# A change to a kernel

A Trainium2 kernel in raw Bass for eight cores. Each change is traced through the code before it is run; then its result is given, and at the end why.

## The inputs

From the reference program:

~~~python
kernel_name = 'mk_seq_postln_d1_jaxref_1024_d42590'
def setup_inputs(seed: int = 0):
    np.random.seed(seed)
    _w = jnp.asarray
    def _L0_attn_setup():
        import jax, jax.numpy as jnp
        import numpy as np
        NUM_HEADS = 16
        NEG = -1000000000.0
        def _split_heads(t, h):
            *lead, s, hd = t.shape
            return jnp.swapaxes(t.reshape(*lead, s, h, hd // h), -3, -2)
        key = jax.random.key(seed)
        ks = jax.random.split(key, 5)
        B, S, D = (4, 2048, 1024)
        scale = 1.0 / np.sqrt(D)
        return {'x': jax.random.normal(ks[0], (B, S, D), dtype=jnp.float32), 'WQ': jax.random.normal(ks[1], (D, D), dtype=jnp.float32) * scale, 'WK': jax.random.normal(ks[2], (D, D), dtype=jnp.float32) * scale, 'WV': jax.random.normal(ks[3], (D, D), dtype=jnp.float32) * scale, 'WO': jax.random.normal(ks[4], (D, D), dtype=jnp.float32) * scale}
    _L0_attn_in = _L0_attn_setup()
    def _L0_ffn_setup():
        import jax, jax.numpy as jnp
        import numpy as np
        EPS_RMS = 1e-06
        EPS_ACT = 1e-05
        def simple_rms_norm(x):
            ms = jnp.mean(jnp.square(x), axis=-1, keepdims=True)
            return x * jax.lax.rsqrt(ms + EPS_RMS)
        def activation_quant(x):
            absmax = jnp.max(jnp.abs(jax.lax.stop_gradient(x)), axis=-1, keepdims=True)
            scale = 127.0 / jnp.clip(absmax, EPS_ACT, None)
            q = jnp.clip(jnp.round(x * scale), -128.0, 127.0) / scale
            return x + jax.lax.stop_gradient(q - x)
        key = jax.random.key(seed)
        k1, k2, k3 = jax.random.split(key, 3)
        B, S, D_IN, D_OUT = (8, 8192, 1024, 1024)
        x = jax.random.normal(k1, (B, S, D_IN), dtype=jnp.float32)
        w_int8 = jax.random.randint(k2, (D_OUT, D_IN), -128, 128, dtype=jnp.int32)
        weight_scale = jnp.float32(127.0 / 0.06)
        bias = jax.random.normal(k3, (D_OUT,), dtype=jnp.float32) * 0.01
        return {'x': x, 'w_int8': w_int8, 'weight_scale': weight_scale, 'bias': bias}
    _L0_ffn_in = _L0_ffn_setup()
    _d = {
        "L0_attn_x": _L0_attn_in["x"],
        "L0_attn_WQ": _L0_attn_in["WQ"],
        "L0_attn_WK": _L0_attn_in["WK"],
        "L0_attn_WV": _L0_attn_in["WV"],
        "L0_attn_WO": _L0_attn_in["WO"],
        "L0_ffn_w_int8": _L0_ffn_in["w_int8"],
        "L0_ffn_weight_scale": _L0_ffn_in["weight_scale"],
        "L0_ffn_bias": _L0_ffn_in["bias"],
    }
    _x0 = _d["L0_attn_x"]
    _d["L0_attn_x"] = jax.random.normal(jax.random.fold_in(jax.random.key(seed), 1), (16, 2048, 1024), dtype=_x0.dtype)
    del _x0
    return _d
~~~

## The kernel

This version passes the check below.

~~~python
import numpy as np
from contextlib import ExitStack
import concourse.bass as bass
import concourse.mybir as mybir
from concourse.bass_utils import run_bass_kernel_spmd
F32 = mybir.dt.float32
F16 = mybir.dt.float16
BF16 = mybir.dt.bfloat16
I32 = mybir.dt.int32
AF = mybir.ActivationFunctionType
ALU = mybir.AluOpType
AX = mybir.AxisListType
NCORE = 8
BPC = 2
S = 2048
D = 1024
EXP_SHIFT = -15.0
RNE = 1536.0
NCH = 8
NZ = 4
VS = 66
BASE = 16512
SIZES = (("wq", 16384), ("wk", 16384), ("wv", 16384), ("wo", 16384),
         ("w8", 16384), ("kt", 32768), ("vx", 33792), ("xt", 8192),
         ("qo", 16384), ("pt", 8192), ("os", 2048), ("z", 4096 * NZ),
         ("q16", 2048), ("qt8", 4096), ("bias", 4096), ("mask", 256),
         ("iot", 512), ("sm", 1024))
OFF = {}
_o = BASE
for _n, _s in SIZES:
    OFF[_n] = _o
    _o += _s
assert _o <= 229344, _o
class Filler:
    def __init__(self, name, ns, ready, pieces, done):
        self.name = name
        self.ns = ns
        self.ready = ready
        self.pieces = pieces
        self.done = done
def build_nc():
    nc = bass.Bass("TRN2", target_bir_lowering=False)
    x_h = nc.dram_tensor("x", [BPC, S, D], F32, kind="ExternalInput")
    xt_h = nc.dram_tensor("xt", [BPC, D, S], F32, kind="ExternalInput")
    wq_h = nc.dram_tensor("wqt", [D, D], F32, kind="ExternalInput")
    wk_h = nc.dram_tensor("wkt", [D, D], F32, kind="ExternalInput")
    wv_h = nc.dram_tensor("wvt", [D, D], F32, kind="ExternalInput")
    wo_h = nc.dram_tensor("wot", [D, D], F32, kind="ExternalInput")
    w8_h = nc.dram_tensor("w8t", [D, D], I32, kind="ExternalInput")
    ws_h = nc.dram_tensor("wsc", [1, 1], F32, kind="ExternalInput")
    bias_h = nc.dram_tensor("bias", [1, D], F32, kind="ExternalInput")
    y_h = nc.dram_tensor("y", [BPC, S, D], F32, kind="ExternalOutput")
    with ExitStack() as ctx:
        e = ctx.enter_context
        def at(name, shape, dtype, key, skip=0):
            return nc.alloc_sbuf_tensor_at(name, shape, dtype,
                                           offset=OFF[key] + skip)
        WQ = at("WQ", [128, 8192], BF16, "wq")
        WK = at("WK", [128, 8192], BF16, "wk")
        WV = at("WV", [128, 8192], BF16, "wv")
        WO = at("WO", [128, 8192], BF16, "wo")
        W8 = at("W8", [128, 8192], BF16, "w8")
        KT = at("KT", [128, 16384], BF16, "kt")
        VX = at("VX", [128, 16 * 16 * VS], BF16, "vx")
        XT0 = at("XT0", [128, 4096], BF16, "vx", 12 * 16 * VS * 2)
        XT1 = at("XT1", [128, 4096], BF16, "xt")
        QO = at("QO", [128, 8192], BF16, "qo")
        PT = at("PT", [128, 4096], BF16, "pt")
        OS = at("OS", [128, 1024], BF16, "os")
        Z = at("Z", [128, NZ * 1024], F32, "z")
        Q16 = at("Q16", [128, 1024], F16, "q16")
        QB = at("QB", [128, 1024], BF16, "q16")
        O6 = at("O6", [128, 1024], BF16, "q16")
        QT8 = at("QT8", [128, 2048], BF16, "qt8")
        BIAS = at("BIAS", [128, 1024], F32, "bias")
        MASK = at("MASK", [128, 128], BF16, "mask")
        IOT = at("IOT", [128, 128], I32, "iot")
        SM = at("SM", [128, 256], F32, "sm")
        EB = SM[:, 160:161]
        WS127 = SM[:, 161:162]
        WSB = SM[:, 162:163]
        NHALF = SM[:, 164:166]
        RINV = SM[:, 168:184]
        ps = e(nc.psum_tensor("ps", [128, 4096], F32))
        sem = {k: e(nc.semaphore("sem_" + k)) for k in
               ("t", "v", "s", "m", "x0a", "x0b", "xt", "xv", "wo", "w8", "cb", "bi")}
        for j in range(4):
            sem["wk%d" % j] = e(nc.semaphore("sem_wk%d" % j))
            sem["wq%d" % j] = e(nc.semaphore("sem_wq%d" % j))
        for j in range(2):
            sem["wv%d" % j] = e(nc.semaphore("sem_wv%d" % j))
        for j in range(8):
            sem["ot%d" % j] = e(nc.semaphore("sem_ot%d" % j))
        sem["tr"] = e(nc.semaphore("sem_tr"))
        for j in range(NZ):
            sem["xl%d" % j] = e(nc.semaphore("sem_xl%d" % j))
            sem["ys%d" % j] = e(nc.semaphore("sem_ys%d" % j))
        block = e(nc.Block())
        ops = {k: [] for k in ("t", "v", "s", "g", "y")}
        count = {k: 0 for k in sem}
        known = {k: {} for k in ops}
        def emit(engine, fn):
            ops[engine].append(fn)
        def bump(key, n=1):
            count[key] += n
            return (key, count[key])
        def wait(engine, *toks):
            for key, val in toks:
                if known[engine].get(key, 0) >= val:
                    continue
                known[engine][key] = val
                emit(engine, lambda eng, s=sem[key], val=val:
                     eng.wait_ge(s, val))
        def ap(t, off, *dims):
            return bass.AP(t, off, [list(d) for d in dims])
        def wslice(w_h, W, c0, c1, key):
            def f(eng):
                src = ap(w_h, c0, (D, 128), (128 * D, 8), (1, c1 - c0))
                dst = ap(W, c0, (8192, 128), (1024, 8), (1, c1 - c0))
                eng.dma_start(dst, src).then_inc(sem[key], 16)
            emit("g", f)
            return bump(key, 16)
        def xt_load(dst_t, g, k0, k1, key):
            b, qc = g // 4, g % 4
            def f(eng):
                src = ap(xt_h, b * D * S + k0 * 128 * S + qc * 512,
                         (S, 128), (128 * S, k1 - k0), (1, 512))
                dst = ap(dst_t, k0 * 512, (4096, 128), (512, k1 - k0),
                         (1, 512))
                eng.dma_start(dst, src).then_inc(sem[key], 16)
            emit("g", f)
            return bump(key, 16)
        tok_xt = {}
        tok_w = {}
        x0a = xt_load(XT0, 0, 0, 4, "x0a")
        tok_w["k", 0] = wslice(wk_h, WK, 0, 256, "wk0")
        x0b = xt_load(XT0, 0, 4, 8, "x0b")
        tok_w["q", 0] = wslice(wq_h, WQ, 0, 256, "wq0")
        tok_xt[0] = (x0a, x0b)
        for j in range(1, 4):
            tok_w["k", j] = wslice(wk_h, WK, 256 * j, 256 * j + 256,
                                   "wk%d" % j)
            tok_w["q", j] = wslice(wq_h, WQ, 256 * j, 256 * j + 256,
                                   "wq%d" % j)
        for j in range(2):
            tok_w["v", j] = wslice(wv_h, WV, 512 * j, 512 * j + 512,
                                   "wv%d" % j)
        tok_xt[1] = (xt_load(XT1, 1, 0, 8, "xt"),)
        tok_w["o"] = wslice(wo_h, WO, 0, 1024, "wo")
        tok_w["8"] = wslice(w8_h, W8, 0, 1024, "w8")
        def f(eng):
            eng.iota(IOT[:, :], [[1, 128]],
                     channel_multiplier=-1).then_inc(sem["m"], 1)
        emit("g", f)
        tok_iota = bump("m")
        def f(eng):
            eng.dma_start(WSB, ap(ws_h, 0, (0, 128), (1, 1))
                          ).then_inc(sem["cb"], 16)
        emit("y", f)
        tok_cb = bump("cb", 16)
        def f(eng):
            eng.memset(EB, EXP_SHIFT)
            eng.memset(NHALF, -0.5)
            eng.memset(ap(VX, 64, (256 * VS, 128), (VS, 12 * 16), (1, 1)),
                       1.0).then_inc(sem["v"], 1)
        emit("v", f)
        tok_const = bump("v")
        wait("v", tok_cb, tok_iota)
        def f(eng):
            eng.tensor_single_scalar(MASK[:, :], IOT[:, :], 0.0, ALU.is_ge)
            eng.tensor_scalar(WS127, WSB, 1.0 / 127.0, None,
                              ALU.mult).then_inc(sem["v"], 1)
        consts_fn = f
        ops["v"], vhead = [], ops["v"]
        st = {"now": 0.0, "debt": 0.0, "evac": 0, "open": None, "dve": 0.0,
              "hold": 0.0}
        timed = []
        bg = []
        def later(ns, fn):
            timed.append((st["now"] + ns, len(timed), fn))
        def spend(ns):
            st["now"] += ns
            while True:
                due = [x for x in timed if x[0] <= st["now"]]
                if not due:
                    break
                x = min(due)
                timed.remove(x)
                x[2]()
            while (bg and st["now"] >= st["hold"]
                   and (st["dve"] <= st["now"] or len(bg) > 12)):
                cost, fn = bg.pop(0)
                dve_load(cost)
                fn()
        def dve_load(ns):
            st["dve"] = max(st["dve"], st["now"] - 800.0) + ns
        bank_free = {0: (), 1: ()}
        bank_time = {0: -1.0, 1: -1.0}
        main = []
        def bank_of(n):
            return ps[:, 3072 + n * 512:3072 + n * 512 + 512]
        def take(lst):
            for k, fl in enumerate(lst):
                if fl.ready():
                    return lst.pop(k)
            return None
        def open_bank(fl):
            n = min((0, 1), key=lambda k: bank_time[k])
            wait("t", *bank_free[n])
            return [fl, n, list(fl.pieces(n))]
        def issue(cur):
            fl, n, pieces = cur
            ns, fn = pieces.pop(0)
            fn()
            st["now"] += ns
            if not pieces:
                bank_free[n] = (fl.done(n),)
                bank_time[n] = st["now"]
                if cur is st["open"]:
                    st["open"] = None
            spend(0.0)
            return ns
        def step():
            if st["open"] is None:
                fl = take(main)
                if fl is None:
                    return 0.0
                st["open"] = open_bank(fl)
            return issue(st["open"])
        def fill(budget):
            st["debt"] += budget
            while st["debt"] > 200.0:
                ns = step()
                if ns == 0.0:
                    st["debt"] = 0.0
                    break
                st["debt"] -= ns
        def left():
            n = sum(fl.ns for fl in main)
            if st["open"] is not None:
                n += sum(p[0] for p in st["open"][2])
            return n
        def force(name):
            if st["open"] is not None and st["open"][0].name == name:
                while st["open"] is not None:
                    step()
            for fl in main:
                if fl.name == name:
                    main.remove(fl)
                    cur = open_bank(fl)
                    while cur[2]:
                        issue(cur)
                    return
        def eight(n, lhs, rhs, toks):
            out = bank_of(n)
            def piece(p):
                def go():
                    if p == 0:
                        wait("t", *toks())
                    def f(eng):
                        for kk in (2 * p, 2 * p + 1):
                            mm = eng.matmul(out, lhs(kk), rhs(kk),
                                            start=(kk == 0), stop=(kk == 7),
                                            skip_group_check=True)
                        if p == 3:
                            mm.then_inc(sem["t"], 1)
                    emit("t", f)
                    if p == 3:
                        bump("t")
                return go
            return [(432.0, piece(p)) for p in range(4)]
        def t_tok():
            return ("t", count["t"])
        def evac_engine(g):
            qc = g % 4
            st["evac"] += 1
            i = st["evac"]
            if g < 0:
                return "s" if i % 2 else "v"
            if qc == 0:
                return "s"
            if qc == 1:
                return "s" if i % 2 else "v"
            return "v"
        def copy_out(engine, dst, src, key):
            if engine == "s":
                emit("s", lambda eng: eng.copy(dst, src).then_inc(
                    sem["s"], 1))
            else:
                dve_load(750.0)
                emit("v", lambda eng: eng.tensor_copy(dst, src).then_inc(
                    sem["v"], 1))
            return bump(engine)
        tok_q, tok_k, tok_v = {}, {}, {}
        state = {"g": -1}
        in_v = (0, 2, 5)
        def xt_of(g):
            return XT0 if g in in_v else XT1
        def proj_filler(which, g, i):
            W = WQ if which == "q" else WK
            X = xt_of(g)
            def pieces(n):
                return eight(
                    n,
                    lambda kk: W[:, kk * 1024 + i * 128:
                                 kk * 1024 + i * 128 + 128],
                    lambda kk: X[:, kk * 512:kk * 512 + 512],
                    lambda: (tok_w[which, i // 2],) + tok_xt[g])
            def done(n):
                en = evac_engine(state["g"])
                if which == "q":
                    sl = (g * 8 + i) % 16
                    dst = QO[:, sl * 512:sl * 512 + 512]
                else:
                    c0 = i * 2048 + (g % 4) * 512
                    dst = KT[:, c0:c0 + 512]
                wait(en, t_tok())
                tok = copy_out(en, dst, bank_of(n), en)
                (tok_q if which == "q" else tok_k)[g, i] = tok
                proj_left[g] -= 1
                if proj_left[g] == 0:
                    later(2500.0, lambda: next_xt(g, t))
                t = t_tok()
                return tok
            def ready():
                if g not in xt_there:
                    return False
                if which == "q" and g >= 2:
                    return wo_left.get(g - 2, 8) == 0
                if which == "k" and g == 4:
                    return state["s_done"].get(3, -1) >= i
                return True
            return Filler((which, g, i), 1728.0, ready, pieces, done)
        def v_filler(g, r, dc):
            X = xt_of(g)
            def pieces(n):
                return eight(
                    n,
                    lambda kk: X[:, kk * 512 + r * 128:
                                 kk * 512 + r * 128 + 128],
                    lambda kk: WV[:, kk * 1024 + dc * 512:
                                  kk * 1024 + dc * 512 + 512],
                    lambda: (tok_w["v", dc],) + tok_xt[g])
            def done(n):
                en = evac_engine(state["g"])
                row = (g % 4) * 4 + r
                dst = ap(VX, row * 16 * VS + dc * 8 * VS, (256 * VS, 128),
                         (VS, 8), (1, 64))
                src = ap(ps, 3072 + n * 512, (4096, 128), (64, 8),
                         (1, 64))
                wait(en, t_tok())
                tok = copy_out(en, dst, src, en)
                tok_v[g, r, dc] = tok
                proj_left[g] -= 1
                t = t_tok()
                if proj_left[g] == 0:
                    later(2500.0, lambda: next_xt(g, t))
                return tok
            def ready():
                if g not in xt_there:
                    return False
                if g == 4:
                    return state["o_done"].get(3, -1) >= dc * 4 + 3
                return True
            return Filler(("v", g, r, dc), 1728.0, ready, pieces, done)
        proj_left = {g: 24 for g in range(NCH)}
        xt_there = {0, 1}
        def next_xt(g, t):
            if g in (2, 5):
                wait("v", t)
                emit("v", lambda eng: eng.memset(
                    ap(VX, 12 * 16 * VS + 64, (256 * VS, 128),
                       (VS, 4 * 16), (1, 1)), 1.0).then_inc(sem["v"], 1))
                tok_ones[g // 4] = bump("v")
            nxt = {0: 2, 1: 3, 3: 4, 4: 6, 6: 7}.get(g)
            if nxt is not None:
                wait("g", t)
                tok_xt[nxt] = (xt_load(xt_of(nxt), nxt, 0, 8,
                                       "xv" if nxt in in_v else "xt"),)
                later(12000.0, lambda: xt_there.add(nxt))
        tok_ones = {}
        def xt5_load(t):
            wait("g", t)
            tok_xt[5] = (xt_load(XT0, 5, 0, 8, "xv"),)
            later(12000.0, lambda: xt_there.add(5))
        subs = [(g, 0, 4) for g in range(NCH - 1)]
        subs += [(NCH - 1, 0, 2), (NCH - 1, 2, 1), (NCH - 1, 3, 1)]
        units = []
        for su, (g, q0, nq) in enumerate(subs):
            first_k = 4 * (g % 4) + q0
            for hp in range(8):
                if nq == 4:
                    kinds = ["d0", "d1", "d2"] + list(range(first_k))
                elif nq == 2:
                    kinds = ["e"] + list(range(0, first_k, 2))
                else:
                    kinds = ["f"] + list(range(first_k % 4, first_k, 4))
                for kd in kinds:
                    units.append((su, hp, kd))
        tok_exp, tok_pv, tok_mask = {}, {}, {}
        tok_oe, tok_ot = {}, {}
        def s_matmuls(u):
            su, hp, kd = units[u]
            g, q0, nq = subs[su]
            k0 = 4 * (g % 4) + q0
            if nq == 1:
                keys = ([k0] + list(range(k0 % 4)) if kd == "f"
                        else list(range(kd, kd + 4)))
                return [(k, j * 128, q0 * 128, 128)
                        for j, k in enumerate(keys)]
            if nq == 2:
                if kd == "e":
                    return [(k0, 0, q0 * 128, 256),
                            (k0 + 1, 256, q0 * 128 + 128, 128)]
                return [(kd, 0, q0 * 128, 256), (kd + 1, 256, q0 * 128, 256)]
            if kd == "d0":
                return [(k0, 0, 0, 512)]
            if kd == "d1":
                return [(k0 + 1, 128, 128, 384), (k0 + 3, 0, 384, 128)]
            if kd == "d2":
                return [(k0 + 2, 256, 256, 256)]
            return [(kd, 0, 0, 512)]
        def emit_s(u):
            su, hp, kd = units[u]
            g = subs[su][0]
            b = g // 4
            if u >= 2:
                st["now"] = max(st["now"], exp_end[u - 2] + 100.0)
            force(("q", g, hp))
            force(("k", g, hp))
            mm = s_matmuls(u)
            wait("t", tok_q[g, hp],
                 *[tok_k[b * 4 + k // 4, hp] for k, _, _, _ in mm])
            if u >= 2:
                wait("t", tok_exp[u - 2])
            else:
                wait("t", tok_const)
            sl = (g * 8 + hp) % 16
            def f(eng):
                for k, c0, q0, n in mm:
                    for s_ in range(2):
                        p0 = 64 * s_
                        last = eng.matmul(
                            ps[:, (u % 2) * 1024 + s_ * 512 + c0:
                               (u % 2) * 1024 + s_ * 512 + c0 + n],
                            KT[p0:p0 + 64, hp * 2048 + k * 128:
                               hp * 2048 + k * 128 + 128],
                            QO[p0:p0 + 64, sl * 512 + q0:
                               sl * 512 + q0 + n],
                            start=True, stop=True, skip_group_check=True)
                last.then_inc(sem["t"], 1)
            emit("t", f)
            tok = bump("t")
            if u + 1 == len(units) or units[u + 1][1] != hp:
                state["s_done"][su] = hp
            wait("s", tok)
            if u >= 4:
                wait("s", tok_pv[u - 4])
            elif u == 0:
                wait("s", tok_const)
            pt0 = (u % 4) * 1024
            s0 = (u % 2) * 1024
            if kd in ("d2", "e", "f"):
                c0, nc_ = {"d2": (256, 256), "e": (0, 384),
                           "f": (0, 128 * len(mm))}[kd]
                dst = ap(PT, pt0 + c0, (4096, 128), (512, 2), (1, nc_))
                src = ap(ps, s0 + c0, (4096, 128), (512, 2), (1, nc_))
            else:
                dst = PT[:, pt0:pt0 + 1024]
                src = ps[:, s0:s0 + 1024]
            emit("s", lambda eng: eng.activation(
                dst, src, AF.Exp, bias=EB, scale=0.125
            ).then_inc(sem["s"], 1))
            tok_exp[u] = bump("s")
            cols = sum(n for _, _, _, n in mm)
            exp_end[u] = (max(exp_end.get(u - 1, 0.0), st["now"] + 600.0)
                          + 60.0 + 1.97 * cols)
            if kd in ("d0", "d1", "d2", "e", "f"):
                wait("g", tok_exp[u], tok_consts2[0])
                m0, step_, nb = {"d0": (0, 128, 1), "d1": (0, 128, 2),
                                 "d2": (256, 128, 1), "e": (0, 256, 2),
                                 "f": (0, 128, 1)}[kd]
                blk = ap(PT, pt0 + m0, (4096, 128), (512, 2), (step_, nb),
                         (1, 128))
                msk = ap(MASK, 0, (128, 128), (0, 2), (0, nb), (1, 128))
                emit("g", lambda eng: eng.tensor_tensor(
                    blk, blk, msk, ALU.mult).then_inc(sem["m"], 1))
                tok_mask[u] = bump("m")
            spend(100.0 + 216.0)
        def pv_lists(u):
            su, hp, kd = units[u]
            g, q0, nq = subs[su]
            k0 = 4 * (g % 4) + q0
            if kd == "e":
                return [(k0, 1, 128)], [(k0, 0, 0), (k0 + 1, 1, 256)]
            if nq == 1:
                if kd == "f":
                    return ([(k, 0, 128 + k * 128) for k in range(k0 % 4)],
                            [(k0, 0, 0)])
                return [(kd + j, 0, j * 128) for j in range(4)], []
            if nq == 2:
                return [(kd + j, q, j * 256 + q * 128)
                        for j in range(2) for q in range(2)], []
            if kd == "d0":
                return [(k0, q, q * 128) for q in (1, 2, 3)], [(k0, 0, 0)]
            if kd == "d1":
                return ([(k0 + 1, 2, 256), (k0 + 1, 3, 384)],
                        [(k0 + 1, 1, 128), (k0 + 3, 3, 0)])
            if kd == "d2":
                return [(k0 + 2, 3, 384)], [(k0 + 2, 2, 256)]
            return [(kd, q, q * 128) for q in range(4)], []
        pv_count = {}
        exp_end = {}
        def o_place(su, hp):
            nq = subs[su][2]
            if nq == 4:
                return 2048, 512, False
            return 2048 + ((su * 8 + hp) % 2) * 512, nq * 65, True
        def emit_pv(u, items, last_of_unit):
            su, hp, kd = units[u]
            g, q0, nq = subs[su]
            b = g // 4
            if not items:
                return
            n0 = pv_count.get((su, hp), 0)
            pv_count[su, hp] = n0 + len(items)
            first_k = 4 * (g % 4) + q0
            total = first_k * nq + nq * (nq + 1) // 2
            i = su * 8 + hp
            if n0 == 0 and i:
                back = 2 if nq < 4 and subs[(i - 2) // 8][2] < 4 else 1
                wait("t", tok_oe[(i - back) // 8, (i - back) % 8])
            o_at, o_head, one = o_place(su, hp)
            wait("t", tok_exp[u])
            for k, _, _ in items:
                key = (b * 4 + k // 4, k % 4, hp // 4)
                force(("v",) + key)
                wait("t", tok_v[key])
                if k >= 12:
                    wait("t", tok_ones[b])
            pt0 = (u % 4) * 1024
            items = list(items)
            def f(eng):
                for j, (k, q, c0) in enumerate(items):
                    for s_ in range(2):
                        h = hp * 2 + s_
                        last = eng.matmul(
                            ps[:, o_at + s_ * o_head + q * 65:
                               o_at + s_ * o_head + q * 65 + 65],
                            PT[:, pt0 + s_ * 512 + c0:
                               pt0 + s_ * 512 + c0 + 128],
                            VX[:, (k * 16 + h) * VS:(k * 16 + h) * VS + 65],
                            start=(n0 + j == 0 and not (one and s_)),
                            stop=(n0 + j == total - 1
                                  and not (one and not s_)),
                            skip_group_check=True)
                last.then_inc(sem["t"], 1)
            emit("t", f)
            tok = bump("t")
            if last_of_unit:
                tok_pv[u] = tok
            if pv_count[su, hp] == total:
                st["hold"] = 0.0
                o_out(su, hp)
            elif total - pv_count[su, hp] <= 4:
                st["hold"] = st["now"] + 2000.0
            spend(60.0 * len(items))
        def o_out(su, hp):
            g, q0, nq = subs[su]
            i = su * 8 + hp
            state["o_done"][su] = hp
            if (g, hp) == (3, 7):
                pv_end = t_tok()
                later(2000.0, lambda: xt5_load(pv_end))
            wait("v", t_tok())
            if su:
                wait("v", tok_ot[(i - 2) // 8, (i - 2) % 8])
            out, o_row, o0 = OS, 1024, (i % 2) * 512
            if su == 0 and i >= 2:
                out, o_row, o0 = ((O6, 1024, (i - 2) * 512) if i < 4 else
                                  (QT8, 2048, (i - 4) * 512))
            r0 = 168 + (i % 2) * 8
            o_at, o_head, _ = o_place(su, hp)
            def f(eng):
                eng.reciprocal(ap(SM, r0, (256, 128), (4, 2), (1, nq)),
                               ap(ps, o_at + 64, (4096, 128), (o_head, 2),
                                  (65, nq)))
                eng.drain()
                eng.tensor_tensor(
                    ap(out, o0, (o_row, 128), (64, 2), (128, nq), (1, 64)),
                    ap(ps, o_at, (4096, 128), (o_head, 2), (65, nq), (1, 64)),
                    ap(SM, r0, (256, 128), (4, 2), (1, nq), (0, 64)),
                    ALU.mult).then_inc(sem["v"], 1)
            emit("v", f)
            dve_load(350.0 + 160.0 * nq)
            tok_oe[su, hp] = bump("v")
            wait("y", tok_oe[su, hp])
            c0 = ((g * 8 + hp) % 16) * 512 + q0 * 128
            key = "ot%d" % (i % 2 if i >= 8 else i)
            emit("y", lambda eng: eng.dma_start_transpose(
                ap(QO, c0, (8192, 128), (128, nq), (1, 128)),
                out[:, o0:o0 + nq * 128]).then_inc(sem[key], 16))
            tok_ot[su, hp] = bump(key, 16)
            if hp == 7:
                later(5500.0 if su < len(subs) - 1 else 3800.0, lambda: state["ot_all"].add(su))
        tok_x, tok_store, tok_sm, tok_q16, tok_qt8 = {}, {}, {}, {}, {}
        tok_sm2, tok_out = {}, {}
        tflag = {"qt8": set(), "resid": set()}
        wo_left = {}
        def zt(n, c0=0, c1=1024):
            z0 = (n % NZ) * 1024
            return Z[:, z0 + c0:z0 + c1]
        def sm(n, c0, c1):
            s0 = (n % 4) * 40
            return SM[:, s0 + c0:s0 + c1]
        def rows(t_h, n, c0=0, c1=D):
            g, r = n // 4, n % 4
            return ap(t_h, (g // 4) * S * D + ((g % 4) * 512 + r * 128) * D
                      + c0, (D, 128), (1, c1 - c0))
        def x_load(n):
            if n >= 4 * NCH:
                return
            if n >= NZ:
                wait("y", tok_store[n - NZ])
            key = "xl%d" % (n % NZ)
            emit("y", lambda eng: eng.dma_start(
                zt(n), rows(x_h, n)).then_inc(sem[key], 16))
            tok_x[n] = bump(key, 16)
        def wo_filler(n, dc):
            g, r = n // 4, n % 4
            su = g if g < NCH - 1 else g + max(0, r - 1)
            def pieces(m):
                return eight(
                    m,
                    lambda kk: QO[:, ((g * 8 + kk) % 16) * 512 + r * 128:
                                  ((g * 8 + kk) % 16) * 512 + r * 128 + 128],
                    lambda kk: WO[:, kk * 1024 + dc * 512:
                                  kk * 1024 + dc * 512 + 512],
                    lambda: (tok_w["o"],) + tuple(tok_ot[su, h]
                                                  for h in range(8)))
            def done(m):
                wo_left[g] = wo_left.get(g, 8) - 1
                wait("v", t_tok(), tok_x[n])
                dve_load(750.0)
                z = zt(n, dc * 512, dc * 512 + 512)
                emit("v", lambda eng: eng.scalar_tensor_tensor(
                    z, bank_of(m), 1.0, z, ALU.mult, ALU.add
                ).then_inc(sem["v"], 1))
                tok = bump("v")
                z_half(n, dc)
                if dc == 1:
                    z_stats(n)
                return tok
            return Filler(("wo", n, dc), 1728.0,
                          lambda: su in state["ot_all"] and n in tok_x,
                          pieces, done)
        def z_half(n, j):
            z = zt(n, j * 512, j * 512 + 512)
            def stats(eng):
                eng.drain()
                eng.bn_stats(sm(n, 16 + 6 * j, 22 + 6 * j), z)
            def high(eng):
                eng.tensor_reduce(sm(n, 2 + j, 3 + j), z, AX.X, ALU.max)
            def low(eng):
                eng.tensor_reduce(sm(n, 4 + j, 5 + j), z, AX.X, ALU.min)
            for f in (stats, high, low):
                bg.append((690.0, lambda f=f: emit("v", f)))
        def z_stats(n):
            def col(j):
                return sm(n, j, j + 1)
            def f(eng):
                eng.drain()
                eng.bn_aggr(sm(n, 0, 2), sm(n, 16, 28))
                eng.tensor_tensor(col(2), col(2), col(3), ALU.max)
                eng.tensor_tensor(col(4), col(4), col(5), ALU.min)
                eng.drain()
                eng.tensor_scalar(col(30), col(1), 1e-5, None, ALU.add)
                eng.tensor_scalar(col(31), col(1), 1.0 + 1e-6, 1e-11,
                                  ALU.mult, ALU.add)
                eng.tensor_scalar(col(12), col(0), -1.0, None, ALU.mult)
                eng.tensor_scalar(col(8), col(2), col(0), None,
                                  ALU.subtract)
                eng.tensor_scalar(col(4), col(4), col(0), -1.0,
                                  ALU.subtract, ALU.mult)
                eng.drain()
                eng.tensor_tensor(col(9), col(8), col(4),
                                  ALU.max).then_inc(sem["v"], 1)
            def go():
                emit("v", f)
                wait("g", bump("v"))
                emit("g", lambda eng: eng.tensor_tensor(
                    sm(n, 6, 8), sm(n, 30, 32), NHALF, ALU.pow).then_inc(
                        sem["m"], 1))
                tok = bump("m")
                later(1500.0, lambda: bg.insert(0, (1200.0,
                                                    lambda: scales(n, tok))))
            bg.append((1200.0, go))
        def scales(n, tok):
            def col(j):
                return sm(n, j, j + 1)
            wait("v", tok)
            def f(eng):
                eng.tensor_scalar(col(10), col(9), col(7), 1e-5,
                                  ALU.mult, ALU.max)
                eng.drain()
                eng.reciprocal(col(11), col(10))
                eng.tensor_scalar(col(15), col(10), WS127, None, ALU.mult)
                eng.drain()
                eng.tensor_scalar(col(13), col(11), col(7), 127.0,
                                  ALU.mult, ALU.mult)
                eng.drain()
                eng.tensor_scalar(col(14), col(13), col(12), RNE,
                                  ALU.mult, ALU.add).then_inc(sem["v"], 1)
            emit("v", f)
            tok_sm[n] = bump("v")
            later(1500.0, lambda: quant(n))
        def quant(n):
            if n and n - 1 not in tok_qt8:
                later(300.0, lambda: quant(n))
                return
            wait("s", tok_sm[n])
            if n:
                wait("s", tok_qt8[n - 1])
            emit("s", lambda eng: eng.activation(
                Q16[:, :], zt(n), AF.Identity, bias=sm(n, 14, 15),
                scale=sm(n, 13, 14)).then_inc(sem["s"], 1))
            tok_q16[n] = bump("s")
            def integers():
                wait("v", tok_q16[n])
                emit("v", lambda eng: eng.tensor_scalar(
                    QB[:, :], Q16[:, :], -RNE, None, ALU.add).then_inc(
                        sem["v"], 1))
                turn(n, bump("v"))
            later(2200.0, lambda: bg.insert(0, (400.0, integers)))
            def resid(j):
                wait("v", tok_q16[n], tok_bias)
                z = zt(n, j * 512, j * 512 + 512)
                emit("v", lambda eng: eng.scalar_tensor_tensor(
                    z, z, sm(n, 6, 7), BIAS[:, j * 512:j * 512 + 512],
                    ALU.mult, ALU.add))
                if j == 1:
                    tflag["resid"].add(n)
            def queue_resid():
                bg.append((750.0, lambda: resid(0)))
                bg.append((750.0, lambda: resid(1)))
            later(2500.0, queue_resid)
        def turn(n, tok):
            if n >= 2 and n - 2 not in tok_ffn:
                later(300.0, lambda: turn(n, tok))
                return
            wait("y", tok)
            if n >= 2:
                wait("y", tok_ffn[n - 2])
            t0 = (n % 2) * 1024
            emit("y", lambda eng: eng.dma_start_transpose(
                ap(QT8, t0, (2048, 128), (128, 8), (1, 128)),
                QB[:, :]).then_inc(sem["tr"], 16))
            tok_qt8[n] = bump("tr", 16)
            later(4000.0, lambda: tflag["qt8"].add(n))
        tok_ffn = {}
        def ffn_filler(n, dc):
            def pieces(m):
                return eight(
                    m,
                    lambda kk: QT8[:, (n % 2) * 1024 + kk * 128:
                                   (n % 2) * 1024 + kk * 128 + 128],
                    lambda kk: W8[:, kk * 1024 + dc * 512:
                                  kk * 1024 + dc * 512 + 512],
                    lambda: (tok_w["8"], tok_qt8[n]))
            def done(m):
                if dc == 1:
                    tok_ffn[n] = t_tok()
                wait("v", t_tok(), tok_sm[n])
                dve_load(800.0)
                z = zt(n, dc * 512, dc * 512 + 512)
                def f(eng):
                    if dc == 0:
                        eng.drain()
                    eng.scalar_tensor_tensor(
                        z, bank_of(m), sm(n, 15, 16), z, ALU.mult, ALU.add
                    ).then_inc(sem["v"], 1)
                emit("v", f)
                tok = bump("v")
                y_half(n, dc)
                if dc == 1:
                    y_stats(n)
                return tok
            return Filler(("ffn", n, dc), 1728.0,
                          lambda: n in tflag["qt8"] and n in tflag["resid"],
                          pieces, done)
        def y_half(n, j):
            def f(eng):
                eng.drain()
                eng.bn_stats(sm(n, 16 + 6 * j, 22 + 6 * j),
                             zt(n, j * 512, j * 512 + 512))
            bg.append((690.0, lambda: emit("v", f)))
        def y_stats(n):
            def f(eng):
                eng.drain()
                eng.bn_aggr(sm(n, 28, 30), sm(n, 16, 28))
                eng.drain()
                eng.tensor_scalar(sm(n, 30, 31), sm(n, 29, 30), 1e-5, None,
                                  ALU.add).then_inc(sem["v"], 1)
            def go():
                emit("v", f)
                on_act = state["g"] % 4 <= 1
                wait("g", bump("v"))
                def power(eng):
                    i = eng.tensor_tensor(sm(n, 31, 32), sm(n, 30, 31),
                                          SM[:, 164:165], ALU.pow)
                    if on_act:
                        eng.drain()
                        i = eng.tensor_scalar(
                            sm(n, 32, 33), sm(n, 28, 29), sm(n, 31, 32),
                            -1.0, ALU.mult, ALU.mult)
                    i.then_inc(sem["m"], 1)
                emit("g", power)
                tok_sm2[n] = bump("m")
                later(1800.0, lambda: out(n, on_act))
            bg.append((700.0, go))
        def out(n, on_act):
            if n == 4 * NCH - 1:
                wait("s", tok_sm2[n])
                emit("s", lambda eng: eng.activation(
                    zt(n, 0, 512), zt(n, 0, 512), AF.Identity,
                    bias=sm(n, 32, 33), scale=sm(n, 31, 32)).then_inc(
                        sem["s"], 1))
                t0 = bump("s")
                wait("v", tok_sm2[n])
                emit("v", lambda eng: eng.tensor_scalar(
                    zt(n, 512, 1024), zt(n, 512, 1024), sm(n, 28, 29),
                    sm(n, 31, 32), ALU.subtract, ALU.mult).then_inc(
                        sem["v"], 1))
                store(n, bump("v"), 512, 1024)
                store(n, t0, 0, 512)
            elif on_act:
                wait("s", tok_sm2[n])
                emit("s", lambda eng: eng.activation(
                    zt(n), zt(n), AF.Identity, bias=sm(n, 32, 33),
                    scale=sm(n, 31, 32)).then_inc(sem["s"], 1))
                store(n, bump("s"))
            else:
                def go():
                    wait("v", tok_sm2[n])
                    emit("v", lambda eng: eng.tensor_scalar(
                        zt(n), zt(n), sm(n, 28, 29), sm(n, 31, 32),
                        ALU.subtract, ALU.mult).then_inc(sem["v"], 1))
                    store(n, bump("v"))
                bg.append((900.0, go))
        def store(n, tok, c0=0, c1=1024):
            wait("y", tok)
            key = "ys%d" % (n % NZ)
            emit("y", lambda eng: eng.dma_start(
                rows(y_h, n, c0, c1), zt(n, c0, c1)).then_inc(sem[key], 16))
            tok_store[n] = bump(key, 16)
            later(4000.0, lambda: x_load(n + NZ))
        state["s_done"], state["o_done"] = {}, {}
        state["ot_all"] = set()
        tok_consts2 = [None]
        ops["v"] = vhead
        emit("v", consts_fn)
        tok_consts2[0] = bump("v")
        for i in range(8):
            main.append(proj_filler("k", 0, i))
            main.append(proj_filler("q", 0, i))
        for dc in range(2):
            for r in range(4):
                main.append(v_filler(0, r, dc))
        while main or st["open"]:
            step()
        wait("y", t_tok())
        for n in range(NZ):
            x_load(n)
        emit("y", lambda eng: eng.dma_start(
            BIAS[:, :], ap(bias_h, 0, (0, 128), (1, 1024))
        ).then_inc(sem["bi"], 16))
        tok_bias = bump("bi", 16)
        def chunk_list(g):
            P = [4 * (g - 1) + r for r in range(4)]
            wo = [[wo_filler(n, dc) for dc in range(2)] for n in P] \
                if g else [[]] * 4
            ff = [[ffn_filler(n, dc) for dc in range(2)] for n in P] \
                if g else [[]] * 4
            if g + 1 < NCH:
                k = [[proj_filler("k", g + 1, i)] for i in range(8)]
                q = [[proj_filler("q", g + 1, i)] for i in range(8)]
                v = [[v_filler(g + 1, r, dc)] for dc in range(2)
                     for r in range(4)]
            else:
                k = q = v = [[]] * 8
            late = []
            if g == 3:
                order = [wo[0], wo[1], k[0], ff[0], wo[2], k[1],
                         ff[1], wo[3], k[2], q[0], ff[2],
                         q[1], k[3], q[2], ff[3], v[0], v[1], q[3],
                         v[2], v[3]]
                late = [v[4], v[5], v[6], v[7], k[4], q[4], k[5], q[5],
                        k[6], q[6], k[7], q[7]]
            else:
                order = [wo[0], wo[1], k[0], k[1], k[2], k[3], ff[0],
                         wo[2], k[4], k[5], ff[1], k[6], wo[3], k[7],
                         v[0], ff[2], v[1], v[2], v[3], ff[3],
                         v[4], v[5], v[6], v[7], q[0], q[1], q[2], q[3]]
                late = [q[4], q[5], q[6], q[7]]
                if g == NCH - 1:
                    order = [wo[0], wo[1], ff[0], wo[2], ff[1], wo[3],
                             ff[2], ff[3]]
                if g == NCH - 2:
                    order = [wo[0], wo[1], wo[2]] + order[2:7] + order[8:]
                if g == 2:
                    order, late = order + late, []
            return sum(order, []), sum(late, [])
        def behind(tiles):
            fl = [wo_filler(n, dc) for n in tiles for dc in range(2)]
            fl += [ffn_filler(n, dc) for n in tiles for dc in range(2)]
            return fl
        carry = []
        pairs = {}
        for p in range(len(units) // 2):
            pairs.setdefault(subs[units[2 * p][0]][0], []).append(p)
        npair = len(units) // 2
        def pv_pair(p, gap, between=None):
            if p < 0:
                gap()
                if between is not None:
                    between()
                gap()
                return
            c, d = 2 * p, 2 * p + 1
            cu, cm = pv_lists(c)
            du, dm = pv_lists(d)
            emit_pv(c, cu, not cm)
            if units[c][:2] != units[d][:2]:
                if cm:
                    wait("t", tok_mask[c])
                    emit_pv(c, cm, True)
                gap()
                if between is not None:
                    between()
                emit_pv(d, du, not dm)
            else:
                gap()
                if between is not None:
                    between()
                emit_pv(d, du, not dm)
                if cm:
                    wait("t", tok_mask[c])
                    emit_pv(c, cm, True)
            if dm:
                wait("t", tok_mask[d])
                emit_pv(d, dm, True)
            gap()
        for g in range(NCH):
            state["g"] = g
            mine, late = chunk_list(g)
            if g == NCH - 1:
                mine += carry
                carry = []
                tiles = [4 * g, 4 * g + 1, 4 * g + 2]
                mine += behind(tiles)
            main.extend(carry)
            main.extend(mine)
            carry = late
            gaps = [2 * len(pairs[g]) - (8 if g == NCH - 1 else 0)]
            def gap():
                fill(left() / max(1, gaps[0]))
                gaps[0] -= 1
            for p in pairs[g]:
                emit_s(2 * p)
                if g % 4 == 3:
                    pv_pair(p - 1, gap, lambda p=p: emit_s(2 * p + 1))
                else:
                    emit_s(2 * p + 1)
                    pv_pair(p - 1, gap)
        state["g"] = NCH
        def gap():
            fill(1728.0)
        pv_pair(npair - 1, gap)
        main.extend(behind([4 * NCH - 1]))
        idle = [0]
        def warm():
            if idle[0] == 0:
                wait("t", tok_exp[len(units) - 1], tok_exp[len(units) - 2])
            idle[0] += 1
            emit("t", lambda eng: eng.matmul(
                ps[:, 0:512], WO[:, 0:128], WO[:, 0:512], start=True,
                stop=True, skip_group_check=True))
        while main or st["open"] or timed or bg:
            if step() == 0.0:
                if main and idle[0] < (12 if len(main) > 2 else 57):
                    warm()
                    spend(216.0)
                else:
                    spend(100.0)
        for n in range(4 * NCH - NZ, 4 * NCH):
            wait("y", tok_store[n])
        @block.tensor
        def _(eng):
            for fn in ops["t"]:
                fn(eng)
        @block.vector
        def _(eng):
            for fn in ops["v"]:
                fn(eng)
        @block.scalar
        def _(eng):
            for fn in ops["s"]:
                fn(eng)
        @block.gpsimd
        def _(eng):
            for fn in ops["g"]:
                fn(eng)
        @block.sync
        def _(eng):
            for fn in ops["y"]:
                fn(eng)
    return nc
_NC_CACHE = None
def kernel(L0_attn_x, L0_attn_WQ, L0_attn_WK, L0_attn_WV, L0_attn_WO,
           L0_ffn_w_int8, L0_ffn_weight_scale, L0_ffn_bias):
    global _NC_CACHE
    x = np.ascontiguousarray(np.asarray(L0_attn_x, dtype=np.float32))
    xt = np.ascontiguousarray(np.swapaxes(x, 1, 2))
    wqt = np.ascontiguousarray(np.asarray(L0_attn_WQ, np.float32).T)
    wkt = np.ascontiguousarray(np.asarray(L0_attn_WK, np.float32).T)
    wvt = np.ascontiguousarray(np.asarray(L0_attn_WV, np.float32).T)
    wot = np.ascontiguousarray(np.asarray(L0_attn_WO, np.float32).T)
    w8t = np.ascontiguousarray(np.asarray(L0_ffn_w_int8, np.int32).T)
    wsc = np.asarray(L0_ffn_weight_scale, np.float32).reshape(1, 1)
    bias = np.asarray(L0_ffn_bias, np.float32).reshape(1, D)
    if _NC_CACHE is None:
        _NC_CACHE = build_nc()
    nc = _NC_CACHE
    in_maps = []
    for c in range(NCORE):
        in_maps.append({
            "x": np.ascontiguousarray(x[c * BPC:(c + 1) * BPC]),
            "xt": np.ascontiguousarray(xt[c * BPC:(c + 1) * BPC]),
            "wqt": wqt, "wkt": wkt, "wvt": wvt, "wot": wot,
            "w8t": w8t, "wsc": wsc, "bias": bias,
        })
    res = run_bass_kernel_spmd(nc, in_maps, core_ids=list(range(NCORE)))
    out = np.concatenate([np.asarray(r["y"]) for r in res.results], axis=0)
    return np.ascontiguousarray(out.astype(np.float32))
~~~

## The check

Each version is built for the chip and then run in the instruction-level simulator with its race detector on. The run must end, and the outputs must be finite and agree with the reference within bounds. A version can fail by a data race, a semaphore race, a deadlock, NaN or inf, wrong values, a read of memory that it has not written, or a refusal by the build. The simulator fills memory that was never written with NaN and refuses most reads of bytes that still belong to an earlier tile.

## Change 1, to the kernel above

~~~diff
--- before.py
+++ after.py
@@ -205,7 +205,9 @@
                     return lst.pop(k)
             return None
         def open_bank(fl):
-            n = min((0, 1), key=lambda k: bank_time[k])
+            held = st["open"][1] if st["open"] is not None else None
+            n = min((k for k in (0, 1) if k != held),
+                    key=lambda k: bank_time[k])
             wait("t", *bank_free[n])
             return [fl, n, list(fl.pieces(n))]
         def issue(cur):
@@ -718,6 +720,9 @@
             if n and n - 1 not in tok_qt8:
                 later(300.0, lambda: quant(n))
                 return
+            if state["g"] % 4 == 3:
+                bg.insert(0, (1000.0, lambda: quant_v(n)))
+                return
             wait("s", tok_sm[n])
             if n:
                 wait("s", tok_qt8[n - 1])
@@ -725,13 +730,26 @@
                 Q16[:, :], zt(n), AF.Identity, bias=sm(n, 14, 15),
                 scale=sm(n, 13, 14)).then_inc(sem["s"], 1))
             tok_q16[n] = bump("s")
+            quantized(n, 2200.0)
+        def quant_v(n):
+            if n:
+                wait("v", tok_qt8[n - 1])
+            def f(eng):
+                eng.drain()
+                eng.tensor_scalar(
+                    Q16[:, :], zt(n), sm(n, 13, 14), sm(n, 14, 15), ALU.mult,
+                    ALU.add).then_inc(sem["v"], 1)
+            emit("v", f)
+            tok_q16[n] = bump("v")
+            quantized(n, 0.0)
+        def quantized(n, ns):
             def integers():
                 wait("v", tok_q16[n])
                 emit("v", lambda eng: eng.tensor_scalar(
                     QB[:, :], Q16[:, :], -RNE, None, ALU.add).then_inc(
                         sem["v"], 1))
                 turn(n, bump("v"))
-            later(2200.0, lambda: bg.insert(0, (400.0, integers)))
+            later(ns, lambda: bg.insert(0, (400.0, integers)))
             def resid(j):
                 wait("v", tok_q16[n], tok_bias)
                 z = zt(n, j * 512, j * 512 + 512)
@@ -743,7 +761,7 @@
             def queue_resid():
                 bg.append((750.0, lambda: resid(0)))
                 bg.append((750.0, lambda: resid(1)))
-            later(2500.0, queue_resid)
+            later(ns + 300.0, queue_resid)
         def turn(n, tok):
             if n >= 2 and n - 2 not in tok_ffn:
                 later(300.0, lambda: turn(n, tok))
@@ -961,9 +979,12 @@
             main.extend(carry)
             main.extend(mine)
             carry = late
-            gaps = [2 * len(pairs[g]) - (8 if g == NCH - 1 else 0)]
+            gaps = [2 * len(pairs[g])]
             def gap():
-                fill(left() / max(1, gaps[0]))
+                ns = left() / max(1, gaps[0])
+                if g == NCH - 1:
+                    ns = min(ns, 600.0)
+                fill(ns)
                 gaps[0] -= 1
             for p in pairs[g]:
                 emit_s(2 * p)
~~~

### Trace

1. Hunks in order.
- `open_bank`: leaves out the bank of `st["open"]` when choosing between filler banks 0 and 1 (ps columns 3072 and 3584).
- `quant`: when `state["g"] % 4 == 3` (g = 3 and 7) it queues `quant_v` on `bg`. The old path ends in `quantized(n, 2200.0)`.
- `quant_v`: the Vector engine writes Q16 from Z and SM columns 13 and 14, incrementing sem v instead of sem s.
- `quantized`: holds the old tail, with delays `ns` and `ns + 300`.
- Pacing: the `-8` goes, and for g = 7 each gap budget is capped at 600.

2. Hunk 1. Does the choice ever have no candidate, or a bank still being read? `step` calls `open_bank` only when `st["open"] is None`, so `held` is None and both banks stand as before. `force` calls it while another filler may be open. If bank 0 is held, the choice is only bank 1. `wait("t", *bank_free[n])` then waits for that bank's last evacuation. The forced filler runs to its end before the open one resumes, and `issue` clears `st["open"]` only for `cur is st["open"]`. Its `done` waits on `t_tok()`, the count after its own last matmul. The old rule could have picked the half-filled bank, since `bank_time` is set only at the end; the new rule cannot. At most one bank is held, so the `min` is never empty.

3. Hunk 3, operands. `eng.tensor_scalar(Q16[:, :], zt(n), sm(n, 13, 14), sm(n, 14, 15), ALU.mult, ALU.add)` has an fp32 [128,1024] input, two fp32 [128,1] scalars and an fp16 SBUF output. The Trainium skill's VectorE page requires two pointer scalars to share a dtype, and both are F32. All operands start at partition 0. The value is z·scale + (1536 + shift), within about 1536 ± 128, where fp16 spacing is 1. Internal fp32 makes the cast the integer rounding, as the ScalarE form does; a separate rounding after the product is of order 1e-5, so only values almost at a half can move.

4. Does the Vector engine read columns 13 and 14 before they land? The `scales` function writes both and ends with an increment; `later(1500.0, lambda: quant(n))` follows it, so `quant_v` is emitted on "v" afterwards. There is no `wait("v", tok_sm[n])`, but its first instruction is `eng.drain()`. That drain stands after the column-14 write on the same queue, and it covers column 13 and Z (written by the WO `scalar_tensor_tensor`). RAW is closed by the drain.

5. Is Q16 free at that write? Q16, QB and O6 share bytes at OFF["q16"]. The last user of tile n-1 is the transposing DMA from QB with `then_inc(sem["tr"], 16)`. `wait("v", tok_qt8[n - 1])` waits for its full value. With n = 8 in chunk 3, tok_qt8[7] is ("tr", 128). Only one transpose is ever in flight on `tr`: tile n's is issued after integers(n), which follows the quantising of n, which waited for n-1. So the sum cannot be met by a later DMA's increments. `quant` checks `n - 1 not in tok_qt8` before queuing, so the key exists. O6 belongs to su 0, with i = 2 and 3, whose transposes are waited by `tok_ot` in later `o_out` calls long before g = 3.

6. Readers of Q16 and writers over Z. `integers` does `wait("v", tok_q16[n])`, now a Vector token incremented by the quantising instruction itself; it is earlier in the same queue, so it is met, and it gives the RAW order. In place, fp16 to bf16 has equal element sizes and addresses. `resid(j)` waits on the same token before overwriting Z. Both are emitted after `quantized` sets `tok_q16[n]`. For `ns` = 0, `later(0.0, ...)` fires on the next `spend`, and `turn` is called from `integers`, so `y` waits on the integers token.

7. Switching engines. First trip at g = 3: a previous tile on ScalarE wrote Q16, integers read it, the transpose followed; `tr` orders all of that before the Vector write. Going back to ScalarE at g = 4, or at the tail where `state["g"] = NCH` gives 8 % 4 = 0: `wait("s", tok_sm[n])` and `wait("s", tok_qt8[n - 1])` order it after the Vector instruction and the transpose. If `quant_v` was queued at g = 7 but popped at g = 8, the code is the same. Two tiles cannot both sit in `bg`, by the check on n-1.

8. Was the ScalarE wait on `tok_sm[n]` relied on elsewhere? `out` on ScalarE does `wait("s", tok_sm2[n])`, and that GpSimd token follows a Vector token after the FFN writes. The Exp path has its own `tok_pv` and `tok_exp`. Nothing else borrows the removed wait. SM slots repeat every 4 tiles; tile n+4 reaches z_stats only after x_load(n+4), which waits on `tok_store[n]`.

9. Can the Vector queue, now blocked on a transpose, form a cycle? The transpose of n-1 waits on `tok_ffn[n-3]` and integers(n-1). Every `wait` takes a token already bumped, hence an increment emitted earlier. The single emission order is then a valid order for all five queues, so no cycle exists. The set-up swap of `ops["v"]` is unchanged.

10. Hunk 5 by hand. For g = 7, `gap` now computes left/gaps and caps it at 600; `gaps[0]` starts at twice the pair count, and every pair calls `gap` twice, so it stays positive. What is not issued stays in `main` and is drained by the last loop, where `warm` writes ps[:, 0:512] only after waiting on the last two exps. Deferred chunk-6 WO fillers read QO slots 0..7, while chunk 7 uses 8..15, so nothing overwrites them. The late q fillers of chunk 7 (i = 4..7) may be forced from `emit_s`; their slots were chunk 5's, whose WO tiles are in chunk 6's list, paced as before. `tok_xt[7]` was set when chunk 6's projections ended.

11. Does planning end? ffn(n) needs `qt8` and `resid`; quant(n) needs the transpose of n-1; turn(n) needs ffn(n-2); x_load(n+4) needs store(n). All point backward in tile number. `spend(100.0)` moves the clock past `hold` and `dve`, so `bg` empties. Tile 31 is added at g = 8, so its `on_act` is true and column 32 exists for `out`.

12. Is WO of an older chunk late enough for a forced q to overwrite O^T? Gaps before g = 7 have the same budgets. In g = 3 the WO fillers of tiles 8..11 lead the list and need only x tiles behind stores of 4..7, not the new quantising. A full modelled-clock replay is not done by hand; this remains the residual doubt.

13. Weighing. No fault found. The riskiest new access is the Vector write of Q16 over bytes a DMA reads as QB; `wait("v", tok_qt8[n - 1])` closes it, with `eng.drain()` closing the scalar columns. The forecast is a pass, with small doubt from shifted schedule times.

Verdict before the run: it passes the check (chance of passing: 90 in 100).

### Result

The version passed the check. It also gave the right result on a Trainium2 chip.

## Why change 1 passed

A near version failed with a data race:

~~~text
RaceCondition: Single-core race (core 0)
READ(SM_63) without proper synchronization with prior op WRITE(SM_63) which is DVE instruction #447, but this READ is only synchronized with DVE instructions through #446.
Prior Instruction I-10812 : DVE TensorScalarPtr out=[dt.float32@SM_63_set+94:[[256, 128], [1, 1]]] in=[dt.float32@SM_63_set+93:[[256, 128], [1, 1]], dt.float32@SM_63_set+92:[[256, 128], [1, 1]], 1536] op0=AluOpType.mult reverse0=False op1=AluOpType.add reverse1=False apply_transpose=False is_tensor_scalar_addr=False is_scalar_tensor_tensor=False is_tensor_tensor_scan=False negate_second_output=False  update:S[sem_v]++1
[cut]
~~~

From that version to this one:

~~~diff
--- before.py
+++ after.py
@@ -206,5 +206,7 @@
             return None
         def open_bank(fl):
-            n = min((0, 1), key=lambda k: bank_time[k])
+            held = st["open"][1] if st["open"] is not None else None
+            n = min((k for k in (0, 1) if k != held),
+                    key=lambda k: bank_time[k])
             wait("t", *bank_free[n])
             return [fl, n, list(fl.pieces(n))]
@@ -733,7 +735,10 @@
             if n:
                 wait("v", tok_qt8[n - 1])
-            emit("v", lambda eng: eng.tensor_scalar(
-                Q16[:, :], zt(n), sm(n, 13, 14), sm(n, 14, 15), ALU.mult,
-                ALU.add).then_inc(sem["v"], 1))
+            def f(eng):
+                eng.drain()
+                eng.tensor_scalar(
+                    Q16[:, :], zt(n), sm(n, 13, 14), sm(n, 14, 15), ALU.mult,
+                    ALU.add).then_inc(sem["v"], 1)
+            emit("v", f)
             tok_q16[n] = bump("v")
             quantized(n, 0.0)
~~~

The place most easily broken is the move of the quantising from ScalarE to VectorE. `scales` ends by writing column 13, then column 14, and `quant_v` reads both as per-partition scalars. On ScalarE, `wait("s", tok_sm[n])` ordered that read; `quant_v` has no such wait. The `eng.drain()` that opens its `f` replaces it.

The near version emitted the same `tensor_scalar` with no drain. Its message names the write: out `+94`, in `+93` and `+92`, immediate 1536. With a slot stride of 40 and slot 2, that is `col(14)` from `col(13)` and `col(12)`. The read was ordered only through #446, and the write is #447. The reader is not printed, but only `quant` and `quant_v` read `sm(n, 14, 15)`, and `quant` waits on `tok_sm[n]` first; so the reader is `quant_v`, and only the second hunk touches that read.

The rule comes from the message and the Trainium skill's VectorE page: the flush after each Vector op does not make a same-engine read-after-write safe, and a [P,1] statistic used as the next op's scalar was read stale. The PSUM page says an explicit drain waits for the engine to go fully idle. The changed version also gave the right result on a chip; the near version's chip run is not shown.

The trace in hindsight. The forecast was right, and step 4 decided it: the missing `tok_sm[n]` wait is replaced by `eng.drain()`.

Step 5 is false at "whose transposes are waited by `tok_ot` in later `o_out` calls". `o_out` waits on index i-2 only from i = 8, so on 6 and later, never on 2 or 3. Those are ordered by `wo_filler`, which waits on `tok_ot[su, h]` for all 8 heads before the WO result that leads to quantising.

Step 6 is false at "after `quantized` sets `tok_q16[n]`": `quant` and `quant_v` set it, just before they call `quantized`. The order that the step needs still holds.

Step 12 is false at "the WO fillers of tiles 8..11 lead the list". The g = 3 order is `wo[0], wo[1], k[0], ff[0], wo[2], k[1]`, with `wo[3]` after `ff[1]`; only tiles 8 and 9 lead.

The doubt left in step 12 about shifted schedule times is settled for this build by the passing run.

To carry over. When an operation moves onto the engine that produced its [P,1] scalars and its cross-engine wait goes, check that an explicit drain or a semaphore wait stands between the scalar's last write and the read.
